# A change to a kernel

A Trainium2 kernel in raw Bass. Each change is traced through the code before it is run; then its result is given, and at the end why.

## The inputs

The reference program's inputs, by name, type and shape:

~~~text
x: float32 [256, 512]
src: int32 [8192]
dst: int32 [8192]
L0_gnn_W: float32 [512, 512]
L0_gnn_b: float32 [512]
L0_gnn_diffusion_weights: float32 [4]
L0_mix_w_qkv: float32 [1536, 512]
L0_mix_w_out: float32 [512, 512]
L0_mix_gamma: float32 [512]
L0_ffn_w_gating: float32 [512, 16]
L0_ffn_w1: float32 [16, 512, 64]
L0_ffn_w2: float32 [16, 64, 512]
L1_gnn_W1: float32 [512, 512]
L1_gnn_a_src1: float32 [8, 64]
L1_gnn_a_dst1: float32 [8, 64]
L1_gnn_b1: float32 [512]
L1_gnn_g1: float32 [512]
L1_gnn_beta1: float32 [512]
L1_gnn_W2: float32 [512, 512]
L1_gnn_a_src2: float32 [1, 512]
L1_gnn_a_dst2: float32 [1, 512]
L1_gnn_b2: float32 [512]
L1_gnn_g2: float32 [512]
L1_gnn_beta2: float32 [512]
L1_mix_W_qkv: float32 [512, 1536]
L1_mix_W_out: float32 [512, 512]
L1_mix_b_out: float32 [512]
L1_ffn_Wr: float32 [512, 8]
L1_ffn_br: float32 [8]
L1_ffn_W1: float32 [8, 512, 64]
L1_ffn_b1: float32 [8, 64]
L1_ffn_W2: float32 [8, 64, 512]
L1_ffn_b2: float32 [8, 512]
~~~

## The kernel

This version passes the check below. Parts that the changes do not touch are left out, as marked.

~~~python
import concourse.bass as bass
from concourse import mybir
from contextlib import ExitStack
def gps_two_layers(nc, A, out):
    f32, bf16, f32r = mybir.dt.float32, mybir.dt.bfloat16, mybir.dt.float32r
    i32, u32 = mybir.dt.int32, mybir.dt.uint32
    ALU, ACT, AX = mybir.AluOpType, mybir.ActivationFunctionType, mybir.AxisListType
    P = 128
    N, D = A["x"].shape
    T = N // P
    C = D // P
    EDGES = A["src"].shape[0]
    ET = EDGES // P
    H, HD = 8, 64
    STEPS = A["diffusion"].shape[0] - 1
    EXPERTS = (16, 8)
    FF = 64
    CAP0 = max(min(N, int(N * 2 * 2.0 / EXPERTS[0])), 4)
    CAP1 = max(1, -int(-1.25 * N * 2 // EXPERTS[1]))
    EPS, GATE_EPS = 1e-5, 1e-9
    SLOPE = 0.2
    BIG = 3.0e38
    FAR = 1.0e30
    FIELD_BITS = 12
    FIELD = float(1 << FIELD_BITS)
    ctx = ExitStack()
    with ctx:
        def sb(name, shape, dt=f32):
            return ctx.enter_context(nc.sbuf_tensor(name, shape, dt))
        def sem(name):
# ... lines 31 to 37 stand in the diff
            unit_of[name] = len(units)
            parts = A[name].shape[1] * A[name].shape[2] // UNIT
            flat = A[name].rearrange("p c n -> p (c n)")
            units += [(name, flat[:, i * UNIT:(i + 1) * UNIT]) for i in range(parts)]
        U = len(units)
        class Weight:
            def __init__(self, name):
                self.first, self.width = unit_of[name], A[name].shape[2]
                self.units = A[name].shape[1] * self.width // UNIT
            def unit(self, c):
                return self.first + c * self.width // UNIT
            def at(self, c, c0=0, c1=None):
                o = c * self.width + c0
                n = (self.width if c1 is None else c1) - c0
                return raw[:, (self.first + o // UNIT) % RAWS, o % UNIT:o % UNIT + n]
# ... lines 53 to 60 stand in the diff
        w_router = sb("w_router", [P, C, EXPERTS[1]])
        row_names = ["b_gnn0", "gamma0", "b1", "g1", "beta1", "b2", "g2", "beta2", "b_out1"]
        rows = sb("rows", [P, len(row_names), D])
        row = {n: rows[:, i, :] for i, n in enumerate(row_names)}
        diffusion = sb("diffusion", [P, STEPS + 1])
        b_router = sb("b_router", [P, EXPERTS[1]])
        b_up1 = sb("b_up1", [P, C])
        b_down_hi = sb("b_down_hi", [EXPERTS[1], D], f32r)
        b_down_lo = sb("b_down_lo", [EXPERTS[1], D], f32r)
        att1 = sb("att1", [P, 2, C])
        att2 = sb("att2", [P, 2, C])
        ident = sb("ident", [P, P])
        ones = sb("ones", [P, P])
        before = sb("before", [P, P])
        pick = sb("pick", [2 * H, 2 * H, P], f32r)
        spread = sb("spread", [EXPERTS[0], 8, 2, FF], f32r)
        headmask = sb("headmask", [P, C, H])
        iota_bf = sb("iota_bf", [P, N], bf16)
        iota_f = sb("iota_f", [P, EXPERTS[0]])
        minus_half = sb("minus_half", [P, T])
        edges = sb("edges", [P, 2, ET])
        turn = sb("turn", [P, ET])
        radix = sb("radix", [P, ET])
        xa = sb("xa", [P, T, D])
        xb = sb("xb", [P, T, D])
# ... lines 86 to 116 left out
        A2 = 2 * H + 2
        wa = sb("wa", [P, C, A2])
# ... lines 119 to 129 left out
        attblk = sb("attblk", [P, C, 2 * H])
        stats = sb("stats", [P, T, 6])
        mv = sb("mv", [P, T, 2])
        veps = sb("veps", [P, T])
        rstd = sb("rstd", [P, T])
        kmax = sb("kmax", [P, C])
        ksum = sb("ksum", [P, C])
        kinv = sb("kinv", [P, C])
        qmax = sb("qmax", [P, T, H])
        qsum = sb("qsum", [P, T, H])
        degree = sb("degree", [P, T])
        degree_w = sb("degree_w", [P, STEPS, T])
        E0 = EXPERTS[0]
        lg = sb("lg", [P, T, E0])
        al_slope = lg[:, :, 0:H]
        prob = sb("prob", [P, T, E0])
        prob2 = sb("prob2", [P, T, E0])
        peak, total = sb("peak", [P, T]), sb("total", [P, T])
        weight, flag = sb("weight", [P, T, 2]), sb("flag", [P, T, 2])
        top = sb("top", [P, 2, T, 8])
        top_i = sb("top_i", [P, 2, T, 8], u32)
        top_f = sb("top_f", [P, T, 2])
        mask = sb("mask", [P, T, 2 * E0])
        kept = sb("kept", [P, T, 2 * E0])
        poss = sb("poss", [P, T, 2 * E0])
        gate = sb("gate", [P, T, E0])
# ... lines 156 to 162 stand in the diff
        k_full, kmax_ready, ekT_ready, ek_full, ek_ready = (sem(n) for n in
            ["k_full", "kmax_ready", "ekT_ready", "ek_full", "ek_ready"])
        q_full, q_shifted, q_exp, q_ready, qT_full, qT_ready = (sem(n) for n in
            ["q_full", "q_shifted", "q_exp", "q_ready", "qT_full", "qT_ready"])
        v_full, v_ready, ctx_full, ctx_ready = (sem(n) for n in
            ["v_full", "v_ready", "ctx_full", "ctx_ready"])
        yT_full, yT_ready, o_full, mix_ready = (sem(n) for n in
            ["yT_full", "yT_ready", "o_full", "mix_ready"])
        onehot_used, turn_ready, steps_ready = sem("onehot_used"), sem("turn_ready"), sem("steps_ready")
        onehot_ready, sums_full, countT_ready, count_full, linked_ready, count_ready = (sem(n) for n in
            ["onehot_ready", "sums_full", "countT_ready", "count_full", "linked_ready", "count_ready"])
        h_full, hr_ready, cur_rounded, cur_ready, step_full, step_read = (sem(n) for n in
            ["h_full", "hr_ready", "cur_rounded", "cur_ready", "step_full", "step_read"])
        lgT_full, lgT_ready = sem("lgT_full"), sem("lgT_ready")
        logits_full, shift_ready, gexp_ready, masks_ready, pos_full = (sem(n) for n in
            ["logits_full", "shift_ready", "gexp_ready", "masks_ready", "pos_full"])
        gate_ready, gateT_full, gateT_rounded, gateT_ready, spread_full = (sem(n) for n in
            ["gate_ready", "gateT_full", "gateT_rounded", "gateT_ready", "spread_full"])
        up_full, up_ready, gated, down_full = (sem(n) for n in
            ["up_full", "up_ready", "gated", "down_full"])
        wa_full, wa_ready, al_full, al_ready, alT_full, alT_rounded, alT_ready = (sem(n) for n in
            ["wa_full", "wa_ready", "al_full", "al_ready", "alT_full", "alT_rounded", "alT_ready"])
        src_full, max_ready, mT_full, mT_rounded, mT_ready, hx_full, hx_ready = (sem(n) for n in
            ["src_full", "max_ready", "mT_full", "mT_rounded", "mT_ready", "hx_full", "hx_ready"])
        dst_full, z_ready, max_full, shifted, exp_ready, weight_ready = (sem(n) for n in
            ["dst_full", "z_ready", "max_full", "shifted", "exp_ready", "weight_ready"])
# ... lines 189 to 200 stand in the diff
            return raw_in[u % RAWS], 16 * (u // RAWS + 1)
        block = ctx.enter_context(nc.Block())
        def half(b, i, n=N):
            return bank[b][:, i * n:(i + 1) * n]
        @block.sync
        def _(sp):
            for t in range(T):
                sp.dma_start(xa[:, t, :], A["x"][t * P:(t + 1) * P, :]).then_inc(x_in, 16)
            def load(u0, u1):
                for u in range(u0, u1):
                    if u >= RAWS:
                        sp.wait_ge(*last_read[units[u - RAWS][0]])
                    sp.dma_start(raw[:, u % RAWS, :], units[u][1]).then_inc(raw_in[u % RAWS], 16)
            load(0, 8)
            sp.dma_start(b_down1, A["b_down1"]).then_inc(b_down_in, 16)
            sp.dma_start(w_gate[:, :, :], A["gate"]).then_inc(small_in, 16)
            sp.dma_start(diffusion[:, :], A["diffusion"].partition_broadcast(P)).then_inc(small_in, 16)
            for n in row_names:
                sp.dma_start(row[n], A[n].partition_broadcast(P)).then_inc(small_in, 16)
            sp.dma_start(b_router[:, :], A["b_router"].partition_broadcast(P)).then_inc(small_in, 16)
            sp.dma_start(b_up1[:, :], A["b_up1"]).then_inc(small_in, 16)
            sp.dma_start(w_router[:, :, :], A["router"]).then_inc(small_in, 16)
            for a, n in enumerate(("a_src1", "a_dst1")):
                sp.dma_start(att1[:, a, :], A[n]).then_inc(small_in, 16)
# ... lines 225 to 233 stand in the diff
                sp.dma_start(out[t * P:(t + 1) * P, :], xa[:, t, :]).then_inc(stored, 16)
            sp.wait_ge(stored, 16 * T)
        SMALLS = 16 * (2 + len(row_names) + 7)
        @block.gpsimd
        def _(pool):
            n = [0]
            def then(ins):
                n[0] += 1
                ins.then_inc(pool_step, 1)
                pool.wait_ge(pool_step, n[0])
            def fill(dst, base, pattern, cm):
                then(nc.gpsimd.affine_select(out=dst, in_=dst.bitcast(f32), compare_op=ALU.not_equal, fill=1.0,
                                             base=base, pattern=pattern, channel_multiplier=cm))
            nc.gpsimd.iota(iota_i[:, :], pattern=[[1, N]], base=0, channel_multiplier=0).then_inc(iota_ready, 1)
            then(nc.gpsimd.memset(minus_half[:, :], -0.5))
            then(nc.gpsimd.memset(ident[:, :], 0.0))
            fill(ident[:, :], 0, [[-1, P]], 1)
            nc.gpsimd.memset(ctxbd[:, :, :], 0.0).then_inc(consts, 1)
            def roots(i):
                for t in range(T):
                    pool.wait_ge(var_ready, T * i + t + 1)
                    nc.gpsimd.tensor_tensor(rstd[:, t:t + 1], veps[:, t:t + 1], minus_half[:, t:t + 1], ALU.pow)\
                        .then_inc(rstd_ready, 1)
            roots(0)
# ... lines 258 to 267 left out
            pool.wait_ge(small_in, SMALLS)
            for a in range(2):
                then(nc.gpsimd.tensor_tensor(attblk[:, :, a * H:(a + 1) * H], headmask[:, :, :],
# ... lines 271 to 281 left out
        def _(act):
            def copy(dst, src):
                return nc.scalar.activation(dst, src, ACT.Copy)
            def xT_part(i, b):
# ... lines 286 to 288 left out
                copy(xT[:, :, 0:P], bank[b][:, :].rearrange("p (c n) -> p c n", c=C)).then_inc(xT_ready[0], 1)
            def mix_exps(L):
                for m in range(C):
# ... lines 292 to 294 left out
                    nc.scalar.activation(ekT[:, m, :], half(4 + m // 2, m % 2), ACT.Exp,
                                         bias=kmax[:, m:m + 1], accum_out=ksum[:, m:m + 1]).then_inc(ekT_ready, 1)
# ... lines 297 to 300 left out
            def mix_v(L, banks, tiles=range(T)):
                for t in tiles:
# ... lines 303 to 305 left out
                    copy(v[:, t, :], bank[banks[t]][:, :]).then_inc(v_ready, 1)
            def yT_part(L, banks, parts=range(2)):
                for j in parts:
                    act.wait_ge(yT_full, 2 * L + j + 1)
                    if L:
                        act.wait_ge(o_full, 2)
                    copy(yT[:, 2 * j:2 * j + 2, :], bank[banks[j]][:, :].rearrange("p (c n) -> p c n", c=2))\
                        .then_inc(yT_ready, 1)
            def lgT_part(L, b):
                act.wait_ge(lgT_full, L + 1)
                copy(lgT[0:EXPERTS[L], :], bank[b][0:EXPERTS[L], 0:N]).then_inc(lgT_ready, 1)
            def gate_exp(L):
                act.wait_ge(shift_ready, L + 1)
                nc.scalar.activation(prob[:, :, 0:EXPERTS[L]], lg[:, :, 0:EXPERTS[L]], ACT.Exp)\
                    .then_inc(gexp_ready, 1)
            def elu(g, tiles=range(T)):
                for t in tiles:
                    act.wait_ge(y_ready, T * g + t + 1)
                    nc.scalar.activation(g_b[:, t, :], g_a[:, t, :], ACT.Exp).then_inc(elu_exp, 1)
            def diffuse(i, banks):
                for t in range(T):
                    act.wait_ge(step_full, T * i + t + 1)
                    nc.scalar.activation(cur_hi[:, (i + 1) % 2, t, :], bank[banks[t]][:, :], ACT.Copy,
                                         scale=degree[:, t:t + 1]).then_inc(cur_rounded, 1)
# ... lines 330 to 339 stand in the diff
                        act.wait_ge(onehot_used, j - RING + 1)
                    nc.scalar.activation(onehot[:, j % RING, P:P + N], iota_bf[:, :], ACT.Sign,
                                         bias=turn[:, j:j + 1]).then_inc(steps_ready, 1)
# ... lines 343 to 348 stand in the diff
            steps_part(8, 20)
            mix_exps(0)
            steps_part(20, 40)
            mix_q(0)
            steps_part(40, 64)
            mix_v(0, (6, 7))
            for t in range(T):
                act.wait_ge(ek_full, t + 1)
                copy(ek[:, t, :], bank[4 + t][:, :]).then_inc(ek_ready, 1)
            for j in range(2):
                act.wait_ge(qT_full, j + 1)
                copy(qT[:, 2 * j:2 * j + 2, :], bank[4 + j][:, :].rearrange("p (c n) -> p c n", c=2))\
                    .then_inc(qT_ready, 1)
            for t in range(T):
                act.wait_ge(hr_ready, t + 1)
                copy(cur_hi[:, 0, t, :], hr[:, t, :]).then_inc(cur_rounded, 1)
            yT_part(0, (4, 5))
            act.wait_ge(linked_ready, 2)
            copy(count[:, :, :], bank[3][:, :].rearrange("p (c n) -> p c n", c=T)).then_inc(count_ready, 1)
# ... lines 368 to 379 stand in the diff
                act.wait_ge(up_full, m // 2 + 1)
                nc.scalar.activation(hid[:, m, :], half(m // 2, m % 2), ACT.Relu).then_inc(up_ready, 1)
            def hx_part(t):
                act.wait_ge(hx_full, t + 1)
                copy(hx[:, t, :, 0:HD], bank[2 + t][:, :].rearrange("p (h n) -> p h n", h=H)).then_inc(hx_ready, 1)
            def alT_part(g, b):
                k = (2 * H, 2)[g]
                act.wait_ge(alT_full, g + 1)
                copy(alT_hi[0:k, :], bank[b][0:k, 0:N]).then_inc(alT_rounded, 1)
            def exp_weights(j):
                for s in range(T):
                    act.wait_ge(shifted, 2 * j + s + 1)
                    nc.scalar.activation(logit[:, s, 2 * j:2 * j + 2, :], logit[:, s, 2 * j:2 * j + 2, :],
                                         ACT.Exp).then_inc(exp_ready, 1)
            def edge_logits(j):
                act.wait_ge(dst_full, j + 1)
                for s in range(T):
                    for h in range(2):
# ... lines 398 to 403 stand in the diff
            act.wait_ge(al_full, 1)
            copy(al[:, :, :], bank[4][:, N:N + T * 2 * H].rearrange("p (t n) -> p t n", t=T)).then_inc(al_ready, 1)
            hx_part(1)
            act.wait_ge(mT_full, 1)
# ... lines 408 to 414 stand in the diff
            edge_logits(2)
            exp_weights(1)
            edge_logits(3)
            mix_exps(1)
            exp_weights(2)
            exp_weights(3)
            mix_q(1)
            mix_v(1, (5, 4), (0,))
            mix_v(1, (5, 4), (1,))
            for t in range(T):
                act.wait_ge(ek_full, 2 + t + 1)
                copy(ek[:, t, :], bank[2 + t][:, :]).then_inc(ek_ready, 1)
            act.wait_ge(kinv_ready, 1)
            for m in range(C):
                act.wait_ge(qT_full, 2 + m // 2 + 1)
                nc.scalar.activation(qT[:, m, :], half(4 + m // 2, m % 2), ACT.Copy,
                                     scale=kinv[:, m:m + 1]).then_inc(qT_ready, 1)
            elu(0, (0,))
            act.wait_ge(ctx_full, 2)
            for r in range(2):
                p0, p1 = r * HD, (r + 1) * HD
                copy(ctxbd[p0:p1, :, p0:p1], bank[3][p0:p1, :].rearrange("p (m n) -> p m n", m=C)[:, :, p0:p1])\
                    .then_inc(ctx_ready, 1)
            elu(0, (1,))
# ... lines 439 to 442 left out
            copy(al[:, :, 0:2], bank[7][:, N:N + T * 2].rearrange("p (t a) -> p t a", t=T))\
# ... lines 444 to 450 left out
            copy(mT_hi[0:1, :], bank[6][0:1, 0:N]).then_inc(mT_rounded, 1)
# ... lines 452 to 454 left out
            for t in range(T):
                act.wait_ge(hx_full, 2 + t + 1)
                copy(h2[:, t, :], bank[5 - t][:, :]).then_inc(hx_ready, 1)
# ... lines 458 to 462 left out
            for m in range(C):
                if m == 2:
                    gateT_part(1, 7)
                act.wait_ge(up_full, 4 + m // 2 + 1)
# ... lines 467 to 469 left out
        def _(dve):
# ... lines 471 to 478 left out
            def variance(i, t, src):
                go(V.bn_stats(stats[:, t, :], src))
                settle()
                go(V.bn_aggr(mv[:, t, :], stats[:, t, :]))
                settle()
                if i:
                    dve.wait_ge(rstd_ready, T * (i - 1) + t + 1)
                V.tensor_scalar(veps[:, t:t + 1], mv[:, t, 1:2], EPS, None, ALU.add).then_inc(var_ready, 1)
            def variances(i, src):
                for t in range(T):
                    if i:
                        settle(T - 1)
                    go(V.bn_stats(stats[:, t, :], src(t)))
                for t in range(T):
                    settle(T - 1)
                    go(V.bn_aggr(mv[:, t, :], stats[:, t, :]))
                for t in range(T):
                    settle(T - 1 - t)
                    if i:
                        dve.wait_ge(rstd_ready, T * (i - 1) + t + 1)
                    V.tensor_scalar(veps[:, t:t + 1], mv[:, t, 1:2], EPS, None, ALU.add).then_inc(var_ready, 1)
# ... lines 500 to 509 left out
            def k_max(L, parts=range(2)):
                for j in parts:
                    dve.wait_ge(k_full, 2 * L + j + 1)
                    V.tensor_reduce(kmax[:, 2 * j:2 * j + 2], bank[4 + j][:, :].rearrange("p (c n) -> p c n", c=2),
# ... lines 514 to 625 left out
                    go(V.tensor_reduce(flag[:, :, :], pairs(kept), AX.X, ALU.add))
                    settle()
                    go(V.tensor_tensor(weight[:, :, :], weight[:, :, :], flag[:, :, :], ALU.mult))
                    settle()
                    normed(weight[:, :, :], weight[:, :, :])
                settle()
                go(V.tensor_tensor(pairs(kept), pairs(kept), bc(weight[:, :, :], [P, T, 2, E]), ALU.mult))
                settle()
                V.tensor_tensor(gate[:, :, 0:E], kept[:, :, 0:E], kept[:, :, E:2 * E], ALU.add).then_inc(gate_ready, 1)
            def gateT_part(L, b):
                E = EXPERTS[L]
                dve.wait_ge(gateT_rounded, L + 1)
                V.tensor_tensor(gateT_lo[0:E, :], bank[b][0:E, 0:N], gateT_hi[0:E, :].bitcast(f32), ALU.subtract)\
                    .then_inc(gateT_ready, 1)
            def gate_hidden(L, banks):
                pairs = 4 if L == 0 else 2
                def scaled(j):
                    dve.wait_ge(up_ready, 8 * L + 2 * j + 2)
                    dve.wait_ge(spread_full, 4 * L + j + 1)
                    two = slice(2 * j, 2 * j + 2)
                    V.tensor_tensor(hid[:, two, :], hid[:, two, :],
                                    bank[banks[j]][:, :].rearrange("p (c n) -> p c n", c=2), ALU.mult)\
                        .then_inc(gated, 1)
                for j in range(pairs):
                    scaled(j)
# ... lines 651 to 656 stand in the diff
            go(V.tensor_scalar(radix[:, :], edges[:, 0, :], float(P), None, ALU.is_ge))
            V.tensor_scalar(turn[:, :], edges[:, 1, :], -1.0, 0.5, ALU.mult, ALU.add).then_inc(turn_ready, 1)
            settle()
# ... lines 660 to 667 stand in the diff
            settle()
            dve.wait_ge(iota_bf_ready, 1)
            def onehots(j0, j1):
                for j in range(j0, j1):
                    if j >= RING:
                        dve.wait_ge(onehot_used, j - RING + 1)
                    ins = V.tensor_scalar(onehot[:, j % RING, 0:P], iota_bf[:, 0:P], edges[:, 0, j:j + 1],
                                          radix[:, j:j + 1], ALU.is_equal, ALU.mult)
                    if j % 2 == 0:
                        ins = V.tensor_scalar(onehot[:, j % RING, P:P + N], iota_bf[:, :], edges[:, 1, j:j + 1], None,
# ... lines 678 to 683 stand in the diff
            onehots(40, 60)
            dve.wait_ge(b_down_in, 16)
            go(V.tensor_copy(b_down_hi[:, :], b_down1))
            settle()
            V.tensor_tensor(b_down_lo[:, :], b_down1, b_down_hi[:, :].bitcast(f32), ALU.subtract)\
                .then_inc(b_down_ready, 1)
            onehots(60, 64)
            q_norm(0)
            def counts():
                dve.wait_ge(sums_full, 1)
                go(V.tensor_copy(sums[:, 0, :], bank[2][:, 0:N]))
                go(V.tensor_scalar(steps[:, 1:N + 1], bank[3][:, 0:N], 0.5, None, ALU.mult))
                settle()
                go(V.tensor_scalar(steps[:, 0:1], steps[:, N:N + 1], -1.0, None, ALU.mult))
                settle()
                go(V.tensor_tensor(sums[:, 1, :], steps[:, 1:N + 1], steps[:, 0:N], ALU.subtract))
                settle()
                go(V.tensor_copy(sums_i, sums))
                settle()
                go(V.tensor_scalar(sums_i, sums_i, FIELD_BITS, None, ALU.arith_shift_right))
                settle()
                go(V.tensor_scalar(count[:, :, :], sums_i, -1.0, 0.0, ALU.mult, ALU.max))
                settle()
                go(V.scalar_tensor_tensor(far[:, :, :], count[:, :, :], FIELD, sums, ALU.mult, ALU.add))
                V.tensor_tensor(countT[:, 1, :], count[:, 0, :], count[:, 1, :], ALU.add).then_inc(countT_ready, 1)
# ... lines 709 to 711 left out
            dve.wait_ge(small_in, SMALLS)
# ... lines 713 to 735 left out
            dve.wait_ge(b_down_ready, 1)
# ... lines 737 to 761 left out
            def mixture(t):
                dve.wait_ge(o_full, t + 1)
                variance(1, t, bank[t][:, :])
# ... lines 765 to 768 left out
                V.scalar_tensor_tensor(mixed[:, t, :], mixed[:, t, :], rstd[:, t:t + 1], xa[:, t, :],
# ... lines 770 to 777 left out
            def residual(t):
# ... lines 779 to 781 left out
                variance(2, t, xb[:, t, :])
# ... lines 783 to 801 left out
            for t in range(T):
                dve.wait_ge(down_full, t + 1)
                go(V.tensor_tensor(xa[:, t, :], bank[t][:, :], xb[:, t, :], ALU.add))
                settle()
                variance(3, t, xa[:, t, :])
                norm_rows(3, xn[:, t, :], xa[:, t, :], t)
# ... lines 808 to 867 left out
            V.reciprocal(kinv[:, :], ksum[:, :]).then_inc(kinv_ready, 1)
# ... lines 869 to 871 left out
            def gat_norm(g, i):
                gg, beta = (("g1", "beta1"), ("g2", "beta2"))[g]
                variances(i, lambda t: g_a[:, t, :])
# ... lines 875 to 891 left out
            def divided(u):
                def src(t):
                    return bank[AGG[t][u]][:, 0:4 * (HD + 1)].rearrange("p (h n) -> p h n", h=4)
                heads, cols = slice(4 * u, 4 * u + 4), slice(4 * u * HD, 4 * (u + 1) * HD)
# ... lines 896 to 937 left out
            go(V.scalar_tensor_tensor(mixed[:, :, :], x1g[:, :, :], -1.0, xa[:, :, :], ALU.add, ALU.add))
# ... lines 939 to 957 left out
            for t in range(T):
                settle(T - 1 if t == 0 else 0)
                dve.wait_ge(o_full, 2 + t + 1)
                go(V.tensor_tensor(xb[:, t, :], bank[t][:, :], mixed[:, t, :], ALU.add))
                settle()
                variance(6, t, xb[:, t, :])
# ... lines 964 to 968 left out
            for t in range(T):
                dve.wait_ge(down_full, 2 + t + 1)
                V.tensor_tensor(xa[:, t, :], bank[3 + t][:, :], xb[:, t, :], ALU.add).then_inc(out_ready, 1)
        @block.tensor
        def _(pe):
            mm = nc.tensor.matmul
            def product(dst, lhs, rhs, k):
                for c in range(k):
                    ins = mm(dst, lhs(c), rhs(c), start=c == 0, stop=c == k - 1)
                return ins
            def xT_at(c, t=None):
                return xT[:, c, :] if t is None else xT[:, c, t * P:(t + 1) * P]
            def weights_in(w):
                for u in range(w.first, w.first + w.units):
                    pe.wait_ge(*arrived(u))
# ... lines 984 to 990 left out
            def rows_of(name, banks, full, i, tiles=range(T)):
                w = Weight(name)
                for t in tiles:
                    pe.wait_ge(xT_ready[t], i + 1)
                    for c in range(C):
                        if t == 0:
                            pe.wait_ge(*arrived(w.unit(c)))
                        ins = mm(bank[banks[t]][:, :], xT_at(c, t), w.at(c), start=c == 0, stop=c == C - 1)
                    ins.then_inc(full, 1)
            def k_of(name, full, i, parts=range(C)):
                w = Weight(name)
                for t in range(T):
                    pe.wait_ge(xT_ready[t], i + 1)
                for m in parts:
                    for c in range(C):
                        pe.wait_ge(*arrived(w.unit(c)))
                        ins = mm(half(4 + m // 2, m % 2), w.at(c, m * P, (m + 1) * P), xT_at(c),
# ... lines 1008 to 1024 left out
            def context(b):
                for m in range(C):
                    cols = slice(m * P, (m + 1) * P)
                    ins = product(bank[b][:, cols], lambda t: ek[:, t, cols], lambda t: v[:, t, cols], T)
# ... lines 1029 to 1034 left out
            def attn_out(name, t):
                w = Weight(name)
                weights_in(w)
                for m in range(C):
                    ins = mm(bank[t][:, :], yT[:, m, t * P:(t + 1) * P], w.at(m), start=m == 0,
# ... lines 1040 to 1068 left out
            def up(name, m0, m1, part=range(C)):
                w = Weight(name)
                weights_in(w)
                for m in range(m0, m1):
                    for c in part:
                        ins = mm(half(m // 2, m % 2), w.at(c, m * P, (m + 1) * P), xT_at(c),
                                 start=c == 0, stop=c == C - 1)
                    if m % 2 and C - 1 in part:
                        ins.then_inc(up_full, 1)
            def down(name, t, dst, k, L, opened, part=None):
                w = Weight(name)
                cols = slice(t * P, (t + 1) * P)
                for m in part or range(k):
                    if t == 0:
                        pe.wait_ge(gated, 4 * L + m // 2 + 1)
                        pe.wait_ge(*arrived(w.unit(m)))
                    ins = mm(dst, hid[:, m, cols], w.at(m), start=m == 0 and not opened, stop=m == k - 1)
                if m == k - 1:
                    ins.then_inc(down_full, 1)
            def narrow_rows(dst, w, i):
                for t in range(T):
                    pe.wait_ge(xT_ready[t], i + 1)
                return product(dst, w, xT_at, C)
            def logit_rows(b, L, i):
                E = EXPERTS[L]
                narrow_rows(bank[b][0:E, 0:N], lambda c: (w_router if L else w_gate)[:, c, 0:E], i)\
                    .then_inc(lgT_full, 1)
            def logits(b, L):
                E = EXPERTS[L]
                pe.wait_ge(lgT_ready, L + 1)
                for t in range(T):
# ... lines 1100 to 1114 stand in the diff
            pe.wait_ge(iota_bf_ready, 1)
            idle_turns(1, 30)
            pe.wait_ge(consts, 1)
            xT_made(0, xn, (0, 1))
            idle_turns(2, 6)
            k_of("k0", k_full, 0)
            def counts(j0, j1):
                for j in range(j0, j1):
                    pe.wait_ge(onehot_ready, j + 1)
                    if j % 2:
                        pe.wait_ge(steps_ready, j // 2 + 1)
                    ins = mm(half(2 + j % 2, 0), onehot[:, j % RING, 0:P], onehot[:, j % RING, P:P + N],
                             start=j < 2, stop=j >= ET - 2)
                    if j < ET - 1:
                        ins.then_inc(onehot_used, 1)
                return ins
            assert ET // 2 * P <= int(FIELD)
            counts(0, 20)
            rows_of("q0", (0, 1), q_full, 0)
            counts(20, 40)
            rows_of("v0", (6, 7), v_full, 0)
            counts(40, 64).then_inc(sums_full, 1)
            pe.wait_ge(ekT_ready, 4)
            ek_made(0, (4, 5))
            pe.wait_ge(q_shifted, 2)
            rows_of("gnn0", (0, 1), h_full, 0, (0,))
            pe.wait_ge(q_ready, 2)
            pe.wait_ge(ek_ready, 2)
            qT_made((4, 5))
            pe.wait_ge(v_ready, 2)
            context(6)
            rows_of("gnn0", (0, 1), h_full, 0, (1,))
            pe.wait_ge(countT_ready, 2)
            for t in range(T):
                for s in range(T):
                    ins = nc.tensor.transpose(bank[3][:, t * N + s * P:t * N + (s + 1) * P],
                                              countT[:, s, t * P:(t + 1) * P], ident[:, :])
            ins.then_inc(count_full, 1)
            pe.wait_ge(ctx_ready, 2)
            pe.wait_ge(qT_ready, 2)
            yT_made(0, (4, 5))
            def diffuse(i, banks):
                for t in range(T):
                    for s in range(T):
                        adj = linked[:, s, t * P:(t + 1) * P]
                        mm(bank[banks[t]][:, :], adj, cur_hi[:, i % 2, s, :], start=s == 0, stop=False)
                        ins = mm(bank[banks[t]][:, :], adj, cur_lo[:, i % 2, s, :], start=False, stop=s == T - 1)
                    ins.then_inc(step_full, 1)
            pe.wait_ge(hr_ready, 2)
            pe.wait_ge(yT_ready, 2)
            attn_out("out0", 0).then_inc(o_full, 1)
            pe.wait_ge(linked_ready, 2)
            pe.wait_ge(cur_ready, 2)
# ... lines 1168 to 1191 stand in the diff
            up("up0", 1, 4)
            positions(0, 7)
            up("up0", 4, 6)
            gate_rows(0, 6)
            up("up0", 6, 7)
            gate_spread(0, (4, 5, 7, 6))
            up("up0", 7, 8)
# ... lines 1199 to 1209 stand in the diff
            def node_terms(g, b):
                k = (2 * H, 2)[g]
                for t in range(T):
                    dst, cols = bank[b][:, N + t * k:N + (t + 1) * k], slice(t * P, (t + 1) * P)
                    mm(dst, alT_hi[0:k, cols], pick[0:k, 0:k, 0], start=True, stop=False)
                    ins = mm(dst, alT_lo[0:k, cols], pick[0:k, 0:k, 0], start=False, stop=True)
                ins.then_inc(al_full, 1)
            node_rows(0, 6, 2)
            gat1 = Weight("gat1")
            weights_in(gat1)
            for c in (0, 1):
                mm(bank[2][:, :], xT_at(c, 0), gat1.at(c), start=c == 0, stop=False)
            PAIR = (0, 1, 6, 7)
            def broadcast(b, row, rows_hi, rows_lo, full):
                for h in range(2):
# ... lines 1225 to 1230 stand in the diff
            for c in (2, 3):
                ins = mm(bank[2][:, :], xT_at(c, 0), gat1.at(c), start=False, stop=c == 3)
            ins.then_inc(hx_full, 1)
            rows_of("gat1", (2, 3), hx_full, 2, (1,))
            pe.wait_ge(al_ready, 1)
            k_of("k1", k_full, 2, (0, 1))
            pe.wait_ge(max_ready, 5)
            pe.wait_ge(hx_ready, 1)
            for t in range(T):
                ins = nc.tensor.transpose(bank[2][0:2 * H, t * P:(t + 1) * P], less[:, t, :], ident[:, :])
            ins.then_inc(mT_full, 1)
            k_of("k1", k_full, 2, (2,))
            def target_rows(j):
                if j >= 2:
                    pe.wait_ge(shifted, 2 * (j - 2) + 2)
                broadcast((0, 6)[j % 2], 2 * j, mT_hi, mT_lo, dst_full)
                broadcast((1, 7)[j % 2], H + 2 * j, mT_hi, mT_lo, max_full)
            pe.wait_ge(mT_ready, 1)
            target_rows(0)
            target_rows(1)
            k_of("k1", k_full, 2, (3,))
            target_rows(2)
            q1 = Weight("q1")
            weights_in(q1)
            for c in (0, 1):
                mm(bank[2][:, :], xT_at(c, 0), q1.at(c), start=c == 0, stop=False)
            target_rows(3)
            for c in (2, 3):
                ins = mm(bank[2][:, :], xT_at(c, 0), q1.at(c), start=False, stop=c == 3)
# ... lines 1260 to 1265 left out
            def aggregate(u):
                pe.wait_ge(weight_ready, 4 * u + 4)
                pe.wait_ge(shifted, 2 * u + 6)
                for t in range(T):
                    for h in range(4 * u, 4 * u + 4):
                        o = (h % 4) * (HD + 1)
                        ins = product(bank[AGG[t][u]][:, o:o + HD + 1],
# ... lines 1273 to 1289 left out
            gat2 = Weight("gat2")
            weights_in(gat2)
            mm(bank[5][:, :], xT_at(0, 0), gat2.at(0), start=True, stop=False)
# ... lines 1293 to 1297 left out
            mm(bank[5][:, :], xT_at(1, 0), gat2.at(1), start=False, stop=False)
# ... lines 1299 to 1302 left out
            for c in (2, 3):
                ins = mm(bank[5][:, :], xT_at(c, 0), gat2.at(c), start=False, stop=c == 3)
            ins.then_inc(hx_full, 1)
            pe.wait_ge(mT_ready, 2)
            selected(half(7, 0), pick[0:1, 0, :], mT_hi[0:1, :], mT_lo[0:1, :]).then_inc(max_full, 1)
            rows_of("gat2", (5, 4), hx_full, 3, (1,))
            pe.wait_ge(weight_ready, 10)
            for t in range(T):
                ins = product(bank[(2, 6)[t]][:, 0:1], lambda s: logit[:, s, 0, t * P:(t + 1) * P],
# ... lines 1312 to 1314 left out
            for t in range(T):
                product(bank[(3, 7)[t]][:, :], lambda s: logit[:, s, 0, t * P:(t + 1) * P], lambda s: h2[:, s, :], T)\
                    .then_inc(agg_full, 1)
            pe.wait_ge(yT_ready, 4)
            for t in range(T):
                attn_out("out1", t).then_inc(o_full, 1)
            idle_turns(4, 4)
            xT_made(4, xn, (3, 4), (0,))
            idle_turns(4, 24)
            xT_made(4, xn, (3, 4), (1,))
            idle_turns(6, 5)
            logit_rows(5, 1, 4)
# ... lines 1327 to 1335 left out
            idle_turns(2, 12)
            gate_rows(1, 7)
            idle_turns(2, 6)
            gate_spread(1, (2, 5))
            pe.wait_ge(b_down_ready, 1)
            for t in range(T):
                dst = bank[3 + t][:, :]
                cols = slice(t * P, (t + 1) * P)
# ... lines 1344 to 1353 left out
def kernel(**inputs):
# ... lines 1355 to 1368 left out
    arrays = {
        "x": a["x"], "src": a["src"], "dst": a["dst"],
        "k0": _chunks(wk0), "q0": _chunks(wq0), "v0": _chunks(wv0),
        "gnn0": _chunks(a["L0_gnn_W"]), "out0": _chunks(a["L0_mix_w_out"].T),
        "b_gnn0": a["L0_gnn_b"], "diffusion": a["L0_gnn_diffusion_weights"], "gamma0": a["L0_mix_gamma"],
        "gate": _chunks(a["L0_ffn_w_gating"]), "up0": experts_in(a["L0_ffn_w1"]),
        "down0": experts_out(a["L0_ffn_w2"]),
        "gat1": _chunks(a["L1_gnn_W1"]), "w1t": _chunks(a["L1_gnn_W1"].T),
        "gat2": _chunks(a["L1_gnn_W2"]), "w2t": _chunks(a["L1_gnn_W2"].T),
# ... lines 1378 to 1395 left out
~~~

## The check

Each version is built for the chip and then run in the instruction-level simulator with its race detector on. The run must end, and the outputs must be finite and agree with the reference within bounds. A version can fail by a data race, a semaphore race, a deadlock, NaN or inf, wrong values, a read of memory that it has not written, or a refusal by the build. The simulator fills memory that was never written with NaN and refuses most reads of bytes that still belong to an earlier tile.

## Change 1, to the kernel above

~~~diff
--- before.py
+++ after.py
@@ -31,7 +31,7 @@
             return ctx.enter_context(nc.semaphore(name))
         UNIT, RAWS = 2 * D, 18
         raw = sb("raw", [P, RAWS, UNIT])
-        ORDER = ["k0", "q0", "v0", "gnn0", "out0", "up0", "down0",
+        ORDER = ["k0", "q0", "v0", "gnn0", "out0", "w1t", "w2t", "up0", "down0",
                  "gat1", "k1", "q1", "v1", "out1", "gat2", "up1", "down1"]
         unit_of, units = {}, []
         for name in ORDER:
@@ -53,8 +53,6 @@
         ring = sb("ring", [P, 4 * 1024])
         RING = 20
         onehot = ring[:, 0:RING * 192].bitcast(bf16).rearrange("p (j n) -> p j n", j=RING)
-        w1t = ring[:, 2048:4096].rearrange("p (c n) -> p c n", c=C)
-        w2t = ring[:, 0:2048].rearrange("p (c n) -> p c n", c=C)
         hid = ring[:, 0:2048].rearrange("p (c n) -> p c n", c=8)
         logit = ring[:, :].rearrange("p (s h n) -> p s h n", s=T, h=H)
         w_gate = sb("w_gate", [P, C, EXPERTS[0]])
@@ -156,7 +154,7 @@
         bank = [ctx.enter_context(nc.psum_tensor(f"bank{i}", [P, 512], f32)) for i in range(8)]
         x_in, edges_in, small_in, b_down_in = sem("x_in"), sem("edges_in"), sem("small_in"), sem("b_down_in")
         raw_in = [sem(f"raw_in{i}") for i in range(RAWS)]
-        w1t_in, w2t_in, b_down_ready = sem("w1t_in"), sem("w2t_in"), sem("b_down_ready")
+        b_down_ready = sem("b_down_ready")
         consts, iota_ready, iota_bf_ready = sem("consts"), sem("iota_ready"), sem("iota_bf_ready")
         var_ready, rstd_ready, xn_ready = sem("var_ready"), sem("rstd_ready"), sem("xn_ready")
         xT_full, xT_ready = sem("xT_full"), [sem("xT_ready0"), sem("xT_ready1")]
@@ -189,12 +187,12 @@
         agg_full, y_ready, elu_exp, out_ready, stored = (sem(n) for n in
             ["agg_full", "y_ready", "elu_exp", "out_ready", "stored"])
         degree_ready = sem("degree_ready")
-        kinv_ready = sem("kinv_ready")
+        kinv_ready, sign_loaded = sem("kinv_ready"), sem("sign_loaded")
         xn_less_one, sum_full = sem("xn_less_one"), sem("sum_full")
         dve_step, pool_step = sem("dve_step"), sem("pool_step")
         xT_read = {1: (h_full, 2), 2: (up_full, 4), 3: (v_full, 4), 4: (hx_full, 4)}
         last_read = {"k0": (k_full, 2), "q0": (q_full, 2), "v0": (v_full, 2), "gnn0": (h_full, 2),
-                     "out0": (o_full, 2), "up0": (up_full, 4), "down0": (down_full, 2), "gat1": (hx_full, 2),
+                     "out0": (o_full, 2), "w1t": (wa_full, 1), "w2t": (wa_full, 2), "up0": (up_full, 4), "down0": (down_full, 2), "gat1": (hx_full, 2),
                      "k1": (k_full, 4), "q1": (q_full, 4), "v1": (v_full, 4), "out1": (o_full, 4),
                      "gat2": (hx_full, 4)}
         def arrived(u):
@@ -225,9 +223,6 @@
             for a, n in enumerate(("a_src2", "a_dst2")):
                 sp.dma_start(att2[:, a, :], A[n]).then_inc(small_in, 16)
             load(8, 18)
-            sp.wait_ge(sums_full, 1)
-            sp.dma_start(w1t, A["w1t"]).then_inc(w1t_in, 16)
-            sp.dma_start(w2t, A["w2t"]).then_inc(w2t_in, 16)
             load(18, U)
             for t in range(T):
                 sp.wait_ge(out_ready, t + 1)
@@ -330,10 +325,6 @@
             def gateT_part(L, b):
                 act.wait_ge(gateT_full, L + 1)
                 copy(gateT_hi[0:EXPERTS[L], :], bank[b][0:EXPERTS[L], 0:N]).then_inc(gateT_rounded, 1)
-            def wa_part(g, b):
-                act.wait_ge(wa_full, g + 1)
-                w = slice(0, 2 * H) if g == 0 else slice(2 * H, A2)
-                copy(wa[:, :, w], bank[b][:, 0:C * A2].rearrange("p (c n) -> p c n", c=C)[:, :, w]).then_inc(wa_ready, 1)
             def steps_part(j0, j1):
                 for j in range(j0 + 1, j1, 2):
                     if j >= RING:
@@ -343,6 +334,7 @@
             for a, n in enumerate(("src", "dst")):
                 nc.scalar.dma_start(edges_i[:, a, :], A[n].rearrange("(p j) -> p j", p=P)).then_inc(edges_in, 16)
             act.wait_ge(iota_bf_ready, 1)
+            nc.scalar.activation(kmax[:, 0:1], iota_bf[:, 0:1], ACT.Sign).then_inc(sign_loaded, 1)
             act.wait_ge(turn_ready, 1)
             steps_part(0, 8)
             xT_part(0, 0)
@@ -368,12 +360,12 @@
             act.wait_ge(degree_ready, 1)
             diffuse(0, (2, 7))
             diffuse(1, (3, 4))
-            wa_part(0, 6)
-            wa_part(1, 5)
             xT_part(1, 4)
+            act.wait_ge(wa_full, 1)
+            copy(wa[:, :, 0:2 * H], bank[6][:, 0:C * A2].rearrange("p (c n) -> p c n", c=C)[:, :, 0:2 * H])
+            copy(wa[:, 0, 2 * H:A2], bank[6][:, 2 * H:A2]).then_inc(wa_ready, 1)
             lgT_part(0, 6)
             gate_exp(0)
-            act.wait_ge(wa_full, 2)
             for m in range(8):
                 if m == 6:
                     gateT_part(0, 6)
@@ -398,6 +390,9 @@
                         hh = 2 * j + h
                         nc.scalar.activation(logit[:, s, hh, :], half((0, 6)[j % 2], h), ACT.Identity,
                                              bias=al[:, s, hh:hh + 1]).then_inc(z_ready, 1)
+            act.wait_ge(wa_full, 2)
+            copy(wa[:, 1:C, 2 * H:A2], bank[7][:, 0:C * A2].rearrange("p (c n) -> p c n", c=C)[:, 1:C, 2 * H:A2])\
+                .then_inc(wa_ready, 1)
             xT_part(2, 4)
             alT_part(0, 6)
             hx_part(0)
@@ -408,7 +403,6 @@
             copy(mT_hi[:, :], bank[2][0:2 * H, 0:N]).then_inc(mT_rounded, 1)
             act.wait_ge(al_ready, 1)
             act.wait_ge(down_full, 2)
-            act.wait_ge(wa_full, 2)
             edge_logits(0)
             edge_logits(1)
             exp_weights(0)
@@ -651,6 +645,9 @@
             dve.wait_ge(iota_ready, 1)
             V.tensor_copy(iota_bf[:, :], iota_i[:, :]).then_inc(iota_bf_ready, 1)
             go(V.tensor_copy(iota_f[:, :], iota_i[:, 0:E0]))
+            for t in range(T):
+                dve.wait_ge(x_in, 16 * (t + 1))
+                variance(0, t, xa[:, t, :])
             dve.wait_ge(edges_in, 32)
             go(V.tensor_copy(edges[:, :, :], edges_i[:, :, :]))
             settle()
@@ -660,8 +657,6 @@
             go(V.scalar_tensor_tensor(edges[:, 0, :], radix[:, :], -float(P), edges[:, 0, :], ALU.mult, ALU.add))
             settle()
             go(V.tensor_scalar(radix[:, :], radix[:, :], -FIELD - 1.0, 1.0, ALU.mult, ALU.add))
-            dve.wait_ge(x_in, 16 * T)
-            variances(0, lambda t: xa[:, t, :])
             for t in range(T):
                 norm_rows(0, xn[:, t, :], xa[:, t, :], t)
             xT_part(0, 1)
@@ -678,6 +673,7 @@
                                               ALU.is_equal)
                     ins.then_inc(onehot_ready, 1)
             onehots(0, 20)
+            dve.wait_ge(sign_loaded, 1)
             k_max(0)
             onehots(20, 40)
             q_shift(0, (0, 1))
@@ -1100,15 +1096,12 @@
                     ins = nc.tensor.transpose(bank[b][:, N + t * E:N + (t + 1) * E], lgT[0:E, t * P:(t + 1) * P],
                                               ident[0:E, 0:E])
                 ins.then_inc(logits_full, 1)
-            def attention_weights(g, b, parts=range(C)):
-                wt = w2t if g else w1t
-                pe.wait_ge(w2t_in if g else w1t_in, 16)
-                for kc in parts:
-                    o = kc * A2 + (2 * H if g else 0)
-                    ins = product(bank[b][:, o:o + (2 if g else 2 * H)], lambda m: wt[:, m, kc * P:(kc + 1) * P],
-                                  (lambda m: att2[:, :, m]) if g else (lambda m: attblk[:, m, :]), C)
-                if kc == C - 1:
-                    ins.then_inc(wa_full, 1)
+            def attention_weights(g, b, kc):
+                w = Weight(("w1t", "w2t")[g])
+                weights_in(w)
+                o = kc * A2 + (2 * H if g else 0)
+                return product(bank[b][:, o:o + (2 if g else 2 * H)], lambda m: w.at(m, kc * P, (kc + 1) * P),
+                               (lambda m: att2[:, :, m]) if g else (lambda m: attblk[:, m, :]), C)
             def idle_turns(b, count):
                 for _ in range(count):
                     mm(half(b, 0), iota_bf[:, 0:P], iota_bf[:, :], start=True, stop=True)
@@ -1168,24 +1161,31 @@
             diffuse(0, (2, 7))
             attn_out("out0", 1).then_inc(o_full, 1)
             pe.wait_ge(consts, 2)
+            pe.wait_ge(small_in, SMALLS)
             pe.wait_ge(count_ready, 1)
             pe.wait_ge(cur_ready, 4)
             diffuse(1, (3, 4))
-            attention_weights(0, 6, (0, 1))
+            attention_weights(1, 6, 0)
+            idle_turns(5, 9)
             pe.wait_ge(cur_ready, 6)
             pe.wait_ge(step_read, 2)
             diffuse(2, (2, 7))
-            attention_weights(0, 6, (2, 3))
-            attention_weights(1, 5)
-            pe.wait_ge(wa_ready, 2)
+            attention_weights(0, 6, 0)
+            idle_turns(5, 7)
+            attention_weights(0, 6, 1)
+            idle_turns(5, 7)
+            attention_weights(0, 6, 2)
+            idle_turns(5, 3)
             pe.wait_ge(step_read, 4)
             xT_made(1, xn, (4, 5), (0,))
-            idle_turns(5, 8)
+            attention_weights(0, 6, 3).then_inc(wa_full, 1)
+            idle_turns(5, 12)
             xT_made(1, xn, (4, 5), (1,))
-            pe.wait_ge(small_in, SMALLS)
-            logit_rows(6, 0, 1)
             pe.wait_ge(mix_ready, 2)
             pe.wait_ge(step_read, 6)
+            idle_turns(2, 6)
+            pe.wait_ge(wa_ready, 1)
+            logit_rows(6, 0, 1)
             up("up0", 0, 1, (0, 1))
             logits(6, 0)
             up("up0", 0, 1, (2, 3))
@@ -1199,11 +1199,14 @@
             for part in (range(0, 4), range(4, 8)):
                 for t in range(T):
                     down("down0", t, bank[t][:, :], 8, 0, False, part)
-            idle_turns(5, 20)
+            attention_weights(1, 7, 1)
+            idle_turns(5, 5)
+            attention_weights(1, 7, 2)
+            idle_turns(5, 2)
             xT_made(2, xn, (4, 5), (0,))
-            idle_turns(5, 4)
+            attention_weights(1, 7, 3).then_inc(wa_full, 1)
             xT_made(2, xn, (4, 5), (1,))
-            idle_turns(7, 6)
+            idle_turns(6, 6)
             def node_rows(g, b, i):
                 k, o = ((2 * H, 0), (2, 2 * H))[g]
                 narrow_rows(bank[b][0:k, 0:N], lambda c: wa[:, c, o:o + k], i).then_inc(alT_full, 1)
@@ -1225,6 +1228,7 @@
                     ins = selected(half(b, h), pick[:, row + h, :], rows_hi, rows_lo)
                 ins.then_inc(full, 1)
             pe.wait_ge(alT_ready, 1)
+            pe.wait_ge(wa_ready, 2)
             for j in range(4):
                 broadcast(PAIR[j], 2 * j, alT_hi, alT_lo, src_full)
             node_terms(0, 4)
~~~

### Trace

1. Hunks in order.
 - `ORDER` gains `w1t` and `w2t` between `out0` and `up0`, which changes unit numbers and `raw` slots.
 - The `w1t`/`w2t` views of `ring` go.
 - `w1t_in` and `w2t_in` go.
 - `sign_loaded` is new, and `last_read` gains `(wa_full, 1)` and `(wa_full, 2)`.
 - SP loses the `sums_full` wait and two DMAs.
 - ACT: `wa_part` goes; a Sign into `kmax` is added; copies of `wa` come from bank 6, and later from bank 7; two `wa_full` waits go.
 - DVE: `variance(0, t, ...)` moves ahead of the edges and waits on `x_in` per tile; `k_max(0)` waits on `sign_loaded`.
 - PE: `attention_weights` becomes one `kc` per call, spread over banks 6 and 7; idle turns and waits move.

2. Units: `UNIT` is 1024 columns. With D=512, C=4, N=256, T=2, a [P,4,512] weight takes 2 units. k0 to out0 take 0..9, w1t 10..11, w2t 12..13, up0 14..17, down0 18..21, gat1 22..23, k1 24..25, q1 26..27, v1 28..29, out1 30..31, gat2 32..33, up1 34..35. Can a refill overwrite a weight still in use? Unit 28 replaces unit 10 (w1t) after `wa_full` 1, which follows kc=3 of group 0, its last read. Unit 30 replaces unit 12 (w2t) after `wa_full` 2, which follows kc=3 of group 1. Unit 32 waits on `up_full` 4. All three conditions are met by PE work that needs none of the later units. The SP queue is not stuck, since down0 and gat1 come before v1. Closed.

3. The `ring`: `hid` covers columns 0..2047, formerly also w2t. With the wait removed, is anything else still read there? Only the one-hots, whose matmuls precede `up` on PE, and each relu waits on `up_full`. The Trainium skill states that matmuls complete in program order. `logit` still follows `act.wait_ge(down_full, 2)`. Closed.

4. Bank 6, group 1 kc=0: columns 16:18; group 0: columns 0:16, 18:34, 36:52, 54:70. Each group finishes before the next starts, so a start that clears the bank's bits does no harm. `att2` is covered by `pe.wait_ge(small_in, SMALLS)`, placed before; `attblk` by `consts` 2. ACT reads after `wa_full` 1, exactly the written columns. The next write to bank 6 is `logit_rows(6, 0, 1)`, behind `pe.wait_ge(wa_ready, 1)`. The first copy has no increment; the second does. ScalarE is strict FIFO, and `onehots` uses the same form on VectorE. The later `xT_ready` and `lgT_ready` increments also stand between this copy and `node_rows`. Closed.

5. Bank 5 idle turns: `yT_ready` 2 precedes them, and the transposes of t=1 follow them on PE. `idle_turns(2, 6)` follows `step_read` 6, so bank 2 has been read. Moving `mix_ready` 2 and `step_read` 6 before `logit_rows`: could that close a cycle? The producers are the mixture and the last diffusion read, neither of which waits on `lgT_full` in the printed lines. No cycle is visible.

6. Bank 7: `gate_spread` used it, and `down` waits up to `gated` 4, after DVE has read it. The new products write 34:36, 52:54, 70:72; ACT copies `[:, 1:C, 2 * H:A2]`, the same columns, after `wa_full` 2. `wa[:, 0, 16:18]` came from bank 6. The next write to bank 7 is `broadcast(PAIR[j])`, behind `pe.wait_ge(wa_ready, 2)`. ACT waits before `xT_part(2, 4)`, while PE needs only `xn` to reach kc=3. `idle_turns(6, 6)` uses bank 6 after `gated` 4. Closed.

7. Sign: `kmax[:, 0:1]` is written from `iota_bf` after `iota_bf_ready`; DVE writes `kmax` only after `sign_loaded` 1. ACT reaches the Sign without depending on `k_max`. Closed.

8. `variance(0, t, xa[:, t, :])`. The writer on SP is
 `sp.dma_start(xa[:, t, :], A["x"][t * P:(t + 1) * P, :]).then_inc(x_in, 16)`
 for t=0 and t=1, with no wait between, so both DMAs are in flight on one semaphore. Each adds 16, reaching 32. The removed line waited `16 * T` = 32, which only both complete transfers can produce. The new line is `dve.wait_ge(x_in, 16 * (t + 1))`: 16 for t=0, 32 for t=1.

9. Does 16 prove that tile 0 has landed? The Trainium skill's DMA page says that each participating engine posts its own +1, engines finish independently, and completion is not FIFO per issuing engine. It warns about exactly two DMAs in flight sharing one semaphore. Each tile is 128 partitions, so k=16 for both. Engines 0..14 may post for tile 0, and engine 0 also for tile 1, giving 16 while engine 15's partitions of tile 0 are missing. `bn_stats(stats[:, 0, :], xa[:, 0, :])` then reads bytes still being written. The wait at 16 can be met by increments of two different DMAs.

10. Is there another order that saves it? `dve.wait_ge(iota_ready, 1)` comes from GpSimd and says nothing of `x`. No other wait stands between. The other shared counts, `edges_in` 32, `small_in` SMALLS and `stored` 16*T, wait for the full total, and `raw_in` has one semaphore per slot. So the partial wait on `x_in` is a new kind of wait among the printed lines. The trip t=1 waits 32 and is sound.

11. The rest of that move: `var_ready` still counts 1, 2 for `roots(0)`, and with `i` = 0 no `rstd_ready` wait arises. `stats` and `mv` are separated by `settle()`.

12. Weighing: banks, ring and weight slots close. The wait for 16 on `x_in` with two 16-increments in flight does not close; it is present on every build as a wait that different increments can meet, and it is met early, before any matmul on `xn`. The underlying unsafe read of `xa` is the same fault seen as data. The forecast is a semaphore race on `x_in`; a pass would require the simulator to treat the two transfers as completing in issue order.

Verdict before the run: it fails with a semaphore race (chance of passing: 14 in 100).

### Result

The version failed with a semaphore race.

~~~text
SemaphoreRace: DVE (I-494) waits for semaphore $100 x_in >= 16, which can be met by SP (I-52) (incremented it to 16) and also by SP (I-53) (incremented it to 32): on hardware the wait may pass after either.
~~~

## Trying a fix

Steps 8 and 9 found this fault: the DVE wait for `x_in` >= 16 (I-494) is the trip t=0, and SP I-52 and I-53 are the two `xa` loads. The repair can give each tile's load its own count, which keeps the per-tile start.

~~~diff
--- before.py
+++ after.py
@@ -153,5 +153,6 @@
         gate = sb("gate", [P, T, E0])
         bank = [ctx.enter_context(nc.psum_tensor(f"bank{i}", [P, 512], f32)) for i in range(8)]
-        x_in, edges_in, small_in, b_down_in = sem("x_in"), sem("edges_in"), sem("small_in"), sem("b_down_in")
+        x_in = [sem(f"x_in{t}") for t in range(T)]
+        edges_in, small_in, b_down_in = sem("edges_in"), sem("small_in"), sem("b_down_in")
         raw_in = [sem(f"raw_in{i}") for i in range(RAWS)]
         b_down_ready = sem("b_down_ready")
@@ -204,5 +205,5 @@
         def _(sp):
             for t in range(T):
-                sp.dma_start(xa[:, t, :], A["x"][t * P:(t + 1) * P, :]).then_inc(x_in, 16)
+                sp.dma_start(xa[:, t, :], A["x"][t * P:(t + 1) * P, :]).then_inc(x_in[t], 16)
             def load(u0, u1):
                 for u in range(u0, u1):
@@ -647,5 +648,5 @@
             go(V.tensor_copy(iota_f[:, :], iota_i[:, 0:E0]))
             for t in range(T):
-                dve.wait_ge(x_in, 16 * (t + 1))
+                dve.wait_ge(x_in[t], 16)
                 variance(0, t, xa[:, t, :])
             dve.wait_ge(edges_in, 32)
~~~

Each semaphore now has one producer, so 16 on `x_in[t]` can only mean that tile t has landed. The change removed `w1t_in` and `w2t_in` and added `sign_loaded`; one more semaphore brings the total back to that of the passing kernel. The risks are a left-out line that uses `x_in` as one semaphore, and a fault in the moved bank 6 and 7 work that the first message hid. The printed waits give no sign of either. Chance of passing: 86 in 100.

The patched version passed the check.

The run confirms that the message is gone and that the moved work raises no other fault in the simulator; the patched version was not run on a chip. The patch cures the fault and keeps the start per tile, since each `dve.wait_ge(x_in[t], 16)` has one producer. It gives up only one more semaphore. That no left-out line uses `x_in` as one semaphore was a guess, which the passing build bears out.

## Why change 1 failed

The rule is on the Trainium skill's DMA page: the engines of a DMA finish independently, completion is not FIFO per issuing engine, and two DMAs in flight on one semaphore can fill each other's count. Before the change, the wait for `16 * T` protected these lines, because only both loads together can supply 32.

On a chip, `bn_stats` could read parts of tile 0 before they land; that page reports stale partitions measured in that pattern. For this kernel it is not run.

The trace in hindsight. The trace's forecast was right. Steps 8 and 9 decided it, and they hold. Step 10's check that the other shared counts wait for their full totals agrees with the printed lines. The failure alone did not settle the doubts about banks 5, 6 and 7 or the weight slots. The patched version keeps those lines, and its pass shows only that the simulator accepts them. Step 5 found no cycle in the printed lines and could not look at the left-out ones; the patched version ran to its end, so none closed there.

To carry over. When a wait for the sum of several DMAs in flight on one semaphore is split into waits for partial sums, check whether another of those DMAs can supply the count; a semaphore for each load makes each wait specific.
